# A change to a kernel

A Trainium2 kernel in raw Bass. Each change is traced through the code before it is run; then its result is given, and at the end why.

## The inputs

From the reference program:

~~~python
kernel_name = 'mk_macaron_d1_jaxref_r8_b98d78'
_drawn_inputs = setup_inputs
def setup_inputs(seed: int=0):
    np.random.seed(seed)
    _w = jnp.asarray
    def _L0_attn_setup():
        import jax, jax.numpy as jnp
        import numpy as np
        B, N, D = (2, 256, 128)
        H = 16
        HD = D // H
        NEG = -1e+30
        key = jax.random.key(seed)
        ks = jax.random.split(key, 6)
        s = 0.02
        return {'x': jax.random.normal(ks[0], (B, N, D), dtype=jnp.float32), 'Wq': jax.random.normal(ks[1], (D, D), dtype=jnp.float32) * s, 'Wk': jax.random.normal(ks[2], (D, D), dtype=jnp.float32) * s, 'Wv': jax.random.normal(ks[3], (D, D), dtype=jnp.float32) * s, 'Wo': jax.random.normal(ks[4], (D, D), dtype=jnp.float32) * s, 'Wf': jax.random.normal(ks[5], (D, H), dtype=jnp.float32) * s}
    _L0_attn_in = _L0_attn_setup()
    def _L0_ffn_setup():
        import jax, jax.numpy as jnp
        import numpy as np
        TOP_K = 2
        key = jax.random.key(seed)
        k1, k2, k3 = jax.random.split(key, 3)
        B, S, H, E = (4, 256, 128, 8)
        hidden_states = jax.random.normal(k1, (B, S, H), dtype=jnp.float32)
        Wg = jax.random.normal(k2, (H, E), dtype=jnp.float32) * H ** (-0.5)
        We = jax.random.normal(k3, (E, H, H), dtype=jnp.float32) * H ** (-0.5)
        be = jnp.zeros((E, H), dtype=jnp.float32)
        return {'hidden_states': hidden_states, 'Wg': Wg, 'We': We, 'be': be}
    _L0_ffn_in = _L0_ffn_setup()
    _d = {'L0_attn_x': _L0_attn_in['x'], 'L0_attn_Wq': _L0_attn_in['Wq'], 'L0_attn_Wk': _L0_attn_in['Wk'], 'L0_attn_Wv': _L0_attn_in['Wv'], 'L0_attn_Wo': _L0_attn_in['Wo'], 'L0_attn_Wf': _L0_attn_in['Wf'], 'L0_ffn_Wg': _L0_ffn_in['Wg'], 'L0_ffn_We': _L0_ffn_in['We'], 'L0_ffn_be': _L0_ffn_in['be']}
    _x0 = _d['L0_attn_x']
    _d['L0_attn_x'] = jax.random.normal(jax.random.fold_in(jax.random.key(seed), 1), (16, 256, 128), dtype=_x0.dtype)
    del _x0
    return _d
def setup_inputs(seed=0):
    import zlib
    import numpy as np
    out = dict(_drawn_inputs(seed))
    spreads = {'L0_ffn_be': (0.0, 0.1)}
    factors = {'L0_attn_Wq': 8.0, 'L0_attn_Wk': 8.0, 'L0_attn_Wf': 7.049}
    for name, (base, spread) in spreads.items():
        noise = np.random.default_rng([zlib.crc32(name.encode()), seed]).standard_normal(out[name].shape)
        drawn = base * np.exp(spread * noise) if base else spread * noise
        out[name] = jnp.asarray(drawn.astype(out[name].dtype))
    for name, factor in factors.items():
        out[name] = (out[name] * factor).astype(out[name].dtype)
    return out
~~~

## The kernel

This version passes the check below. Parts that the changes do not touch are left out, as marked.

~~~python
import concourse.bass as bass
from concourse import mybir
from contextlib import ExitStack
FP32 = mybir.dt.float32
FP32R = mybir.dt.float32r
BF16 = mybir.dt.bfloat16
U32 = mybir.dt.uint32
ALU = mybir.AluOpType
ACT = mybir.ActivationFunctionType
AX = mybir.AxisListType
P = 128
EPS = 1e-5
BANK = 512
def at_least(eng, sem, value):
    if isinstance(value, int) and value <= 0:
        return
    eng.wait_ge(sem, value)
def wait_apart(eng, sem, value, counted):
    eng.wait_ge(sem, value)
    eng.sem_inc(counted, 1)
def run_steps(eng, step, first, last, body, unroll, after=None):
    lo, hi = body
    for i in range(first, lo):
        step(i, i)
        if after is not None:
            after(i)
    with eng.Fori(0, (hi - lo) // unroll) as k:
        for part in range(unroll):
            step(k * unroll + (lo + part), lo + part)
    for i in range(hi, last):
        step(i, i)
def run_layers(eng, moe1, attention, moe2, groups, seqs, after=None):
    def moe_steps(part, first, last, after=None):
        run_steps(eng, lambda i, s: [part(i, s, k) for k in range(4)], first, last, (2, groups - 2), 2, after)
    def beside(order, i_attention, moe, i_moe):
        for at, which in enumerate(order):
            done = order[:at].count(which)
            if which == "a":
                attention(i_attention, i_attention, done)
            else:
                moe(i_moe, i_moe, done)
    moe_steps(moe1, -2, groups - 2, after)
# ... lines 43 to 49 left out
def constants(nc, ctx, w, c):
    sem = lambda name: ctx.enter_context(nc.semaphore(name))
# ... lines 52 to 54 left out
    E, D = c["E"], P
    def load_weights(sp):
        sp.dma_start(c["we"][:, :, :], w["We"].rearrange("e h d -> h e d")).then_inc(experts_in, 16)
        sp.dma_start(c["wg"][:, :], w["Wg"]).then_inc(experts_in, 16)
    def load_rest(sp):
        sp.wait_ge(zeroed, 1)
        for part in range(3):
            for q in range(4):
                row = 32 * part + q * E
                sp.dma_start(c["bias"][row:row + E, q * D:(q + 1) * D], w["be"]).then_inc(bias_in, 16)
        for name in ("Wq", "Wk", "Wv", "Wf"):
            sp.dma_start(c[name][:, :], w[name]).then_inc(small_in, 16)
        for half in range(2):
            sp.dma_start(c["Wo"][half * 64:(half + 1) * 64, :],
                         w["Wo"].rearrange("(g v r) d -> v g r d", g=4, v=2)[half]).then_inc(small_in, 16)
    def make(pool):
        nc.gpsimd.memset(c["minus_half"][:, :], -0.5).then_inc(pool_made, 1)
        nc.gpsimd.memset(c["ident"][:, :], 0.0).then_inc(filled, 1)
        nc.gpsimd.memset(c["bias"][:, :], 0.0).then_inc(zeroed, 1)
        pool.wait_ge(filled, 1)
        nc.gpsimd.affine_select(out=c["ident"][:, :], in_=c["ident"][:, :], compare_op=ALU.not_equal, fill=1.0,
                                base=0, pattern=[[-1, P]], channel_multiplier=1).then_inc(filled, 1)
        nc.gpsimd.iota(c["expert_no"][:, :], pattern=[[1, E]], base=0, channel_multiplier=0,
                       allow_small_or_imprecise_dtypes=True).then_inc(pool_made, 1)
        pool.wait_ge(pool_made, 2)
    def split_high(act):
        nc.scalar.preload_act_table_set("natural_log_exp_and_others")
        act.wait_ge(experts_in, 16 * 2)
        nc.scalar.activation(c["we_hi"][:, :], c["we"][:, :, :].rearrange("p e d -> p (e d)"), ACT.Copy).then_inc(split_hi, 1)
        nc.scalar.activation(c["wg_hi"][:, :], c["wg"][:, :], ACT.Copy).then_inc(split_hi, 1)
    def split_low(dve):
        dve.wait_ge(split_hi, 2)
        nc.vector.tensor_tensor(c["wg_lo"][:, :], c["wg"][:, :], c["wg_hi"][:, :].bitcast(FP32), ALU.subtract)
        nc.vector.tensor_tensor(c["we_lo"][:, :], c["we"][:, :, :].rearrange("p e d -> p (e d)"),
                                c["we_hi"][:, :].bitcast(FP32), ALU.subtract).then_inc(weights_split, 1)
        dve.wait_ge(pool_made, 2)
    def split_bias(dve):
        dve.wait_ge(bias_in, 16 * 12)
        nc.vector.tensor_copy(c["bias_split"][:, :], c["bias"][:, :]).then_inc(bias_hi, 1)
        dve.wait_ge(bias_hi, 1)
        nc.vector.tensor_tensor(c["bias_split"][64:96, :], c["bias"][64:96, :],
                                c["bias_split"][64:96, :].bitcast(FP32), ALU.subtract).then_inc(bias_hi, 1)
# ... lines 97 to 99 left out
def moe_tiles(nc, ctx, E, Q, D):
    sb = lambda name, shape, dt: ctx.enter_context(nc.sbuf_tensor("m_" + name, shape, dt))
# ... lines 102 to 127 left out
def moe_layer(nc, ctx, c, made, tiles, banks, x_all, tag, x_dram=None, out_dram=None, before=None):
    E, Q, G = c["E"], 4, x_all.shape[1] // 4
    D = P
    sem = lambda name: ctx.enter_context(nc.semaphore(tag + name))
# ... lines 132 to 152 left out
    CH = 8
    def load_group(sp, g):
        at_least(sp, x_in, g * 16)
        sp.dma_start(x_all[:, bass.ds(g * Q, Q), :],
                     x_dram[bass.ds(g * (Q * P), Q * P), :].rearrange("(q p) d -> p q d", p=P)).then_inc(x_in, 16)
    def store(sp):
        with sp.Fori(0, G) as g:
            sp.wait_ge(upper_used, g * Q + Q)
            sp.dma_start(out_dram[bass.ds(g * (Q * P), Q * P), :].rearrange("(q p) d -> p q d", p=P),
                         x_all[:, bass.ds(g * Q, Q), :]).then_inc(stored, 16)
        sp.wait_ge(stored, 16 * G)
    def gpsimd(pool):
        def add_upper(i, q):
            t = i * Q + q
            pool.wait_ge(high_used, t + 1)
            nc.gpsimd.tensor_tensor(pair[:, q % 2], scaled[:, q % 2, 0:2], scaled[:, q % 2, 2:4],
                                    ALU.add).then_inc(pair_done, 1)
            pool.wait_ge(pair_done, t + 1)
            at_least(pool, upper_used, t - 1)
            nc.gpsimd.tensor_tensor(upper[:, q % 2], pair[:, q % 2, 0], pair[:, q % 2, 1],
                                    ALU.add).then_inc(upper_done, 1)
        def rstd_of(n, b):
            wait_apart(pool, mom_done, n, pool_waited)
            nc.gpsimd.tensor_scalar(var_eps[:, b], moments[:, b, :, 1], EPS, None, ALU.add).then_inc(eps_done, 1)
            nc.gpsimd.tensor_scalar(neg_mean[:, b], moments[:, b, :, 0], -1.0, None, ALU.mult).then_inc(neg_done, 1)
            pool.wait_ge(eps_done, n)
            nc.gpsimd.tensor_tensor(rstd[:, b], var_eps[:, b], c["minus_half"][:, 0:Q],
                                    ALU.pow).then_inc(rstd_done, 1)
            pool.wait_ge(neg_done, n)
            pool.wait_ge(rstd_done, n)
            nc.gpsimd.tensor_tensor(shift[:, b], neg_mean[:, b], rstd[:, b], ALU.mult).then_inc(shift_done, 1)
        def part(i, s, q):
            N, B, b, n = s + 2 < G, 0 <= s, s % 2, i + 3
            if B:
                add_upper(i, q)
            if q == 0 and N and not (x_dram is not None and s == -1):
                rstd_of(n, b)
            if q == 0 and x_dram is not None and s == -2:
                rstd_of(2, 1)
        return part
    def scalar(act):
        def experts(i, s, q):
            t = i * Q + q
            act.wait_ge(y_ready, t + 1)
            at_least(act, pair_done, t - 1)
            for j in range(4):
                last = nc.scalar.activation(scaled[:, q % 2, j], y_high[q % 2][:, j * D:(j + 1) * D], ACT.Copy,
                                            scale=gates[:, s % 2, q, 4 + j:5 + j])
            last.then_inc(high_used, 1)
        def exp_gap(i):
            act.wait_ge(chain, (i + 1) * CH + 2)
            nc.scalar.activation(egap[:, :], gap[:, :], ACT.Exp).then_inc(egap_ready, 1)
        def part(i, s, q):
            b, n = s % 2, i + 3
            N, A, B = s + 2 < G, -1 <= s and s + 1 < G, 0 <= s
# ... lines 208 to 226 left out
    def vector(dve):
# ... lines 228 to 230 left out
        def expert(i, s, q, j):
            t = i * Q + q
            if j == 0:
                dve.wait_ge(y_ready, t + 1)
            else:
                dve.wait_ge(low_chain, t * 4 + j)
            nc.vector.scalar_tensor_tensor(out=lower[:, q % 2, j], in0=y_low[q % 2][:, j * D:(j + 1) * D],
                                           scalar=gates[:, s % 2, q, j:j + 1],
                                           in1=tile(t) if j == 0 else lower[:, q % 2, j - 1],
                                           op0=ALU.mult, op1=ALU.add).then_inc(low_chain, 1)
        def finish(t, q):
            dve.wait_ge(upper_done, t + 1)
            dve.wait_ge(low_chain, t * 4 + 4)
            nc.vector.tensor_tensor(tile(t), lower[:, q % 2, 3], upper[:, q % 2], ALU.add).then_inc(upper_used, 1)
        def after_link(n, k):
            dve.wait_ge(chain, (n - 1) * CH + k)
        def first_groups():
            for g in range(2):
                dve.wait_ge(x_in, (g + 1) * 16)
                for k in range(Q):
                    last = nc.vector.bn_stats(stats[:, k], tile(g * Q + k))
                last.then_inc(stat_done, 1)
                dve.wait_ge(stat_done, g + 1)
                for k in range(Q):
                    last = nc.vector.bn_aggr(moments[:, g, k], stats[:, k])
                last.then_inc(mom_done, 1)
                dve.wait_ge(mom_done, g + 1)
        def part(i, s, q):
            N, A, B = s + 2 < G, -1 <= s and s + 1 < G, 0 <= s
# ... lines 260 to 267 left out
            if q == 0 and N and not early:
                if x_dram is not None:
                    dve.wait_ge(x_in, m * 16)
                else:
                    dve.wait_ge(before["x_done"], 2 * m)
                for k in range(Q):
# ... lines 274 to 293 left out
            if q == 2 and A:
# ... lines 295 to 297 left out
                dve.wait_ge(egap_ready, n)
                nc.vector.tensor_scalar(denom[:, :], egap[:, :], 2.0, 2.0, ALU.mult, ALU.add).then_inc(chain, 1)
            if q == 3 and A:
                after_link(n, 6)
# ... lines 302 to 326 left out
            if q == 2 and A:
                after_link(n, 4)
                nc.vector.tensor_tensor(g12[:, 1], egap[:, :], g12[:, 0], ALU.mult).then_inc(chain, 1)
            if B:
                expert(i, s, q, 3)
            if q == 2 and A:
                after_link(n, 5)
                nc.vector.tensor_tensor(hot[:, :, :, :], hot[:, :, :, :],
                                        g12[:, :, :].unsqueeze(3).broadcast_to([P, 2, Q, E]), ALU.mult).then_inc(chain, 1)
            if q == 3 and s == G - 1:
                finish(G * Q - 1, 1)
        return part
    def tensor(pe):
        def experts(i, s, q):
            t = i * Q + q
            b = s % 2
            at_least(pe, low_chain, (t - 1) * 4)
            at_least(pe, high_used, t - 1)
            hi, lo = xt_hi[:, b, q * P:(q + 1) * P], xt_lo[:, b, q * P:(q + 1) * P]
            H = 4 * D
            for k, (x_part, w_part) in enumerate(((hi, c["we_hi"]), (hi, c["we_lo"]), (lo, c["we_hi"]))):
                nc.tensor.matmul(y_low[q % 2][:, :], x_part, w_part[:, 0:H], start=k == 0, stop=k == 2)
                last = nc.tensor.matmul(y_high[q % 2][:, :], x_part, w_part[:, H:2 * H], start=k == 0, stop=k == 2)
            last.then_inc(y_ready, 1)
        def part(i, s, q):
            a, n = (s + 1) % 2, i + 2
            N, A, B = s + 2 < G, -1 <= s and s + 1 < G, 0 <= s
# ... lines 354 to 381 left out
            if q == 3 and N:
                pe.wait_ge(xn_done, i + 3)
                if B:
                    pe.wait_ge(bias_added, i + 1)
                else:
                    at_least(pe, lo_ready, n)
                for k in range(Q):
# ... lines 389 to 393 left out
def attention_layer(nc, ctx, c, made, banks, x_all, S_LEN, before):
    H, D = c["H"], P
    NSEQ = x_all.shape[1] // 2
    HD = D // H
    NG, NU = 4, H // 4
    HW = 16
    ROWS = 3 * HD + 2
    KR = NG * ROWS
    KM = KR + 2
    KD = KM + 3
    SCALE = float(HD) ** -0.5
    N = S_LEN
    sb = lambda name, shape, dt: ctx.enter_context(nc.sbuf_tensor("a_" + name, shape, dt))
    sem = lambda name: ctx.enter_context(nc.semaphore("a_" + name))
    stats = sb("stats", [P, 2, 6], FP32)
    moments = sb("moments", [P, 2, 2], FP32)
    var_eps = sb("var_eps", [P, 2], FP32)
    rstd = sb("rstd", [P, 2], FP32)
    xn = sb("xn", [P, 2, D], FP32)
    xt = sb("xt", [P, N], FP32)
    f = sb("f", [H, N], FP32)
    neg_abs = sb("neg_abs", [H, N], FP32)
    exp_f = sb("exp_f", [H, N], FP32)
    log_f = sb("log_f", [H, N], FP32)
    log_sig = sb("log_sig", [H, N], FP32)
    neg_c = sb("neg_c", [H, N], FP32)
    c_parts = sb("c_parts", [H, 2, N], FP32R)
    wq_dgu = sb("wq_dgu", [P, D], FP32)
    wk_dgu = sb("wk_dgu", [P, D], FP32)
    ones_row = sb("ones_row", [H, N], FP32)
    zero_row = sb("zero_row", [P, N], FP32)
    ones_r = sb("ones_r", [2, NU * N], FP32R)
    q_parts = sb("q_parts", [P, 2, N], FP32R)
    k_parts = sb("k_parts", [P, 2, N], FP32R)
    q_rows = [sb(f"q_rows{b}", [KD, H, N], FP32R) for b in range(3)]
    k_rows = [sb(f"k_rows{b}", [KD, NU, N], FP32R) for b in range(3)]
    q_dense = sb("q_dense", [KR, NU, P], FP32R)
    k_heads = sb("k_heads", [KR, H, P], FP32R)
    v_sb = [sb(f"v{b}", [P, 2 * H // 2, 3, HW], FP32) for b in range(3)]
    neg_max = sb("neg_max", [P, 2, H], FP32)
    max_parts = sb("max_parts", [P, 2, 2, H], FP32R)
    max_t = [sb(f"max_t{t}", [2 * H, P], FP32R) for t in range(2)]
    weights = [sb(f"weights{n}", [P, 8, P], FP32) for n in range(6)]
    out_t = sb("out_t", [P, 2, 2 * P], FP32)
    recip = sb("recip", [P, 2, H], FP32)
    attn = sb("attn", [P, 2, H, HD], FP32)
    attn_t = sb("attn_t", [P, N], FP32)
    ident16 = sb("ident16", [P, P], BF16)
    mask16 = sb("mask16", [P, 4, P], BF16)
    later_q = sb("later_q", [3, 2, P], FP32)
    later_k = sb("later_k", [3, 2, P], FP32)
    score_bank = banks[0:2]
    wt_bank = banks[2:4]
    out_bank = banks[4:6]
    side_bank = banks[6]
    proj_bank = banks[7]
    q_ps, k_ps = proj_bank[:, 0:N], proj_bank[:, N:2 * N]
    set_up, zeroed, ones_in, v_zeroed = sem("set_up"), sem("zeroed"), sem("ones_in"), sem("v_zeroed")
    stat_done, mom_done, eps_done = sem("stat_done"), sem("mom_done"), sem("eps_done")
    rstd_done, xn_done = sem("rstd_done"), sem("xn_done")
    xt_ready, xt_copied = sem("xt_ready"), sem("xt_copied")
    f_ready, f_copied, neg_abs_done = sem("f_ready"), sem("f_copied"), sem("neg_abs_done")
    exp_done, log_done, log_sig_done = sem("exp_done"), sem("log_done"), sem("log_sig_done")
    c_done, c_hi_done, c_lo_done = sem("c_done"), sem("c_hi_done"), sem("c_lo_done")
    qk_ready, qk_hi_done, qk_lo_done = sem("qk_ready"), sem("qk_hi_done"), sem("qk_lo_done")
    v_ready, v_copied = sem("v_ready"), sem("v_copied")
    rows_in, direct_in, dense_set = sem("rows_in"), sem("direct_in"), sem("dense_set")
    scores_ready, max_done = sem("scores_ready"), sem("max_done")
    max_hi_done, max_split = sem("max_hi_done"), sem("max_split")
    max_t_ready, max_copied = sem("max_t_ready"), sem("max_copied")
    max_in = [sem("max_in0"), sem("max_in1")]
    wt_ready, wt_exp, wt_causal, av_done = sem("wt_ready"), sem("wt_exp"), sem("wt_causal"), sem("av_done")
    later_set, zero_set = sem("later_set"), sem("zero_set")
    out_copied, turned_ready = sem("out_copied"), sem("turned_ready")
    recip_done, attn_done = sem("recip_done"), sem("attn_done")
    attn_t_ready, attn_t_copied = sem("attn_t_ready"), sem("attn_t_copied")
    proj_ready, proj_added = sem("proj_ready"), sem("proj_added")
    dve_waited, sp_waited, pool_waited = sem("dve_waited"), sem("sp_waited"), sem("pool_waited")
    k_stored, q_stored, c_stored, w_ordered = sem("k_stored"), sem("q_stored"), sem("c_stored"), sem("w_ordered")
    LOADS = NG + 1
    raw = lambda tile: tile[(slice(None),) * len(tile.shape)].bitcast(FP32)
    q_dram = nc.dram_tensor("q_stage", (3, 3 * HD, NG, NU, N), FP32, kind="Internal").ap()
    k_dram = nc.dram_tensor("k_stage", (3, ROWS, NG, NU, N), FP32, kind="Internal").ap()
    f_part = lambda s: 2 if s >= 0 else 3
    def constant_rows(sp):
        sp.wait_ge(zeroed, 4)
        ones = ones_r[:, :].bitcast(FP32).rearrange("r (u n) -> r u n", u=NU)
        for b in range(3):
            for g in range(NG):
                sp.dma_start(raw(q_rows[b])[NG * 3 * HD + g:KR:NG, NU * g:NU * (g + 1), :], ones).then_inc(ones_in, 16)
            sp.dma_start(raw(k_rows[b])[KR:KM, :, :], ones).then_inc(ones_in, 16)
        sp.wait_ge(dense_set, 2)
        sp.wait_ge(later_set, 5)
        for b in range(3):
            sp.dma_start(raw(q_rows[b])[KM:KD, :, :], later_q[:, :, :].rearrange("a t n -> a (t n)").unsqueeze(1)
                         .broadcast_to([3, H, N])).then_inc(ones_in, 16)
            sp.dma_start(raw(k_rows[b])[KM:KD, :, :], later_k[:, :, :].rearrange("a t n -> a (t n)").unsqueeze(1)
                         .broadcast_to([3, NU, N])).then_inc(ones_in, 16)
    def sync(sp):
        def step(i, s):
            if 0 <= s + 1 < NSEQ:
                b, n = (s + 1) % 3, i + 2
                if 0 <= s:
                    wait_apart(sp, scores_ready, i * 12 + 1, sp_waited)
                at_least(sp, wt_ready, (i - 1) * 12)
                sp.wait_ge(q_stored, n * 16 * 3)
                def load_direct():
                    sp.dma_start(raw(q_dense)[0:NG * 3 * HD, :, :],
                                 q_dram[b, :, :, :, 0:P].rearrange("r g u n -> (r g) u n")).then_inc(direct_in, 16)
                    sp.wait_ge(k_stored, n * 16 * 3)
                    sp.wait_ge(c_stored, n * 16 * 2)
                    for g in range(NG):
                        sp.dma_start(raw(k_heads)[g:KR:NG, NU * g:NU * (g + 1), :],
                                     k_dram[b, :, g, :, 0:P]).then_inc(direct_in, 16)
                if s < 0:
                    load_direct()
                for g in range(NG):
                    sp.dma_start(raw(q_rows[b])[g:NG * 3 * HD:NG, NU * g:NU * (g + 1), :],
                                 q_dram[b, :, g]).then_inc(rows_in, 16)
                wait_apart(sp, k_stored, n * 16 * 3, sp_waited)
                sp.wait_ge(c_stored, n * 16 * 2)
                sp.dma_start(raw(k_rows[b])[0:KR, :, :], k_dram[b].rearrange("r g u n -> (r g) u n")).then_inc(rows_in, 16)
                if 0 <= s:
                    sp.wait_ge(scores_ready, i * 12 + 4)
                    load_direct()
            if 0 <= s + 2 < NSEQ:
                b, n = (s + 2) % 3, i + 3
                sp.wait_ge(qk_lo_done, n * 2)
                for r, part in enumerate((0, 1, 0)):
                    sp.dma_start(k_dram[b, r * HD:(r + 1) * HD].rearrange("d g u n -> (d g u) n"),
                                 raw(k_parts)[:, part, :]).then_inc(k_stored, 16)
                for r, part in enumerate((0, 0, 1)):
                    sp.dma_start(q_dram[b, r * HD:(r + 1) * HD].rearrange("d g u n -> (d g u) n"),
                                 raw(q_parts)[:, part, :]).then_inc(q_stored, 16)
                sp.wait_ge(c_lo_done, n)
                for part in range(2):
                    sp.dma_start(k_dram[b, 3 * HD + part].rearrange("g u n -> (g u) n"), raw(c_parts)[:, part, :]).then_inc(c_stored, 16)
        run_steps(sp, step, -2, NSEQ + 2, (2, 2 + (NSEQ - 4) // 3 * 3), 3)
    def set_up_rows(pool, b):
        nc.gpsimd.memset(q_rows[b][:, :, :].bitcast(U32), 0).then_inc(zeroed, 1)
    def zero_rows(act, b):
        act.wait_ge(zero_set, 1)
        nc.scalar.activation(q_rows[b][:, :, :], zero_row[0:KD, :].unsqueeze(1).broadcast_to([KD, H, N]),
                             ACT.Copy).then_inc(zeroed, 1)
    def set_up_zero(pool):
        nc.gpsimd.memset(zero_row[:, :], 0.0).then_inc(zero_set, 1)
    def set_up_dense(pool):
        nc.gpsimd.memset(raw(q_dense), 1.0).then_inc(dense_set, 1)
        nc.gpsimd.memset(k_heads[:, :, :].bitcast(U32), 0).then_inc(dense_set, 1)
    def set_up_columns(pool):
        for b in range(3):
            nc.gpsimd.memset(v_sb[b][:, :, :, :], 0.0).then_inc(v_zeroed, 1)
            pool.wait_ge(v_zeroed, b + 1)
            nc.gpsimd.memset(v_sb[b][:, :, 0:3:2, HD:HD + 1], 1.0)
    def set_up_masks(pool):
        nc.gpsimd.memset(ones_r[:, :].bitcast(FP32), 1.0).then_inc(zeroed, 1)
        nc.gpsimd.memset(ones_row[:, :], 1.0)
        nc.gpsimd.memset(ident16[:, :], 0.0)
        nc.gpsimd.memset(later_q[:, :, :], 0.0).then_inc(later_set, 1)
        nc.gpsimd.memset(later_k[:, :, :], 1.0).then_inc(later_set, 1)
        nc.gpsimd.memset(mask16[:, :, :], 0.0).then_inc(set_up, 1)
        pool.wait_ge(set_up, 1)
        nc.gpsimd.affine_select(out=ident16[:, :], in_=ident16[:, :], compare_op=ALU.not_equal, fill=1.0,
                                base=0, pattern=[[-1, P]], channel_multiplier=1)
        pool.wait_ge(later_set, 2)
        nc.gpsimd.affine_select(out=later_q[:, :, :], in_=later_q[:, :, :], compare_op=ALU.is_ge, fill=-1e30,
                                base=-32, pattern=[[0, 2], [1, P]], channel_multiplier=-32).then_inc(later_set, 1)
        nc.gpsimd.affine_select(out=later_k[:, :, :], in_=later_k[:, :, :], compare_op=ALU.is_ge, fill=0.0,
                                base=-32, pattern=[[0, 2], [1, P]], channel_multiplier=-32).then_inc(later_set, 1)
        pool.wait_ge(later_set, 4)
        nc.gpsimd.affine_select(out=later_k[:, :, :], in_=later_k[:, :, :], compare_op=ALU.is_ge, fill=0.0,
                                base=63, pattern=[[0, 2], [-1, P]], channel_multiplier=32).then_inc(later_set, 1)
        nc.gpsimd.affine_select(out=mask16[:, :, :], in_=mask16[:, :, :], compare_op=ALU.is_ge, fill=-1e30,
                                base=0, pattern=[[0, 4], [-1, P]], channel_multiplier=1).then_inc(set_up, 1)
        pool.wait_ge(set_up, 2)
    def gpsimd(pool):
        def causal(i, s, k):
            wait_apart(pool, wt_exp, i * 12 + 2 * k + 2, pool_waited)
            heads = slice(0, 8) if k < 2 else slice(4, 8)
            diagonal = weights[k][:, heads, :]
            nc.gpsimd.affine_select(out=diagonal, in_=diagonal, compare_op=ALU.is_ge, fill=0.0, base=0,
                                    pattern=[[0, heads.stop - heads.start], [1, P]],
                                    channel_multiplier=-1).then_inc(wt_causal, 1)
        def rstd_of(n):
            pool.wait_ge(eps_done, n)
            nc.gpsimd.tensor_tensor(rstd[:, :], var_eps[:, :], c["minus_half"][:, 0:2], ALU.pow).then_inc(rstd_done, 1)
        def split_max(i, s, t):
            wait_apart(pool, max_done, i * 12 + (12 if t else 4), pool_waited)
            nc.gpsimd.tensor_tensor(max_parts[:, t, 0], neg_max[:, t], zero_row[:, 0:H], ALU.add).then_inc(max_hi_done, 1)
            pool.wait_ge(max_hi_done, i * 2 + t + 1)
            nc.gpsimd.tensor_tensor(max_parts[:, t, 1], neg_max[:, t], max_parts[:, t, 0].bitcast(FP32),
                                    ALU.subtract).then_inc(max_split, 1)
        def part(i, s, j):
            if j == 2 and 0 <= s < NSEQ:
                split_max(i, s, 0)
            if j == 5 and 0 <= s < NSEQ:
                split_max(i, s, 1)
            if 0 <= s - 1 < NSEQ:
                causal(i - 1, s - 1, j)
            if s == -2 and j == 0:
                rstd_of(i + 3)
            if j == 3 and 0 <= s + 3 < NSEQ:
                rstd_of(i + 4)
            if j == 5 and 0 <= s + 2 < NSEQ:
                n = i + 3
                pool.wait_ge(c_done, n)
                at_least(pool, c_stored, (n - 1) * 16 * 2)
                nc.gpsimd.tensor_tensor(c_parts[:, 0], neg_c[:, :], zero_row[0:H, :], ALU.add).then_inc(c_hi_done, 1)
                pool.wait_ge(c_hi_done, n)
                nc.gpsimd.tensor_tensor(c_parts[:, 1], neg_c[:, :], c_parts[:, 0].bitcast(FP32), ALU.subtract).then_inc(c_lo_done, 1)
        return part
    def order_columns(act):
        act.wait_ge(made["small_in"], 16 * 6)
        for ordered, name in ((wq_dgu, "Wq"), (wk_dgu, "Wk")):
            nc.scalar.activation(ordered[:, :].rearrange("p (d g u) -> p d g u", g=NG, u=NU),
                                 c[name][:, :].rearrange("p (g u d) -> p d g u", g=NG, u=NU), ACT.Copy).then_inc(w_ordered, 1)
    def scalar(act):
        def copy_max(i, s, t):
            act.wait_ge(max_t_ready, i * 2 + t + 1)
            at_least(act, max_in[t], i * 16 * 2)
            nc.scalar.activation(max_t[t][:, :], side_bank[0:2 * H, 0:P], ACT.Copy).then_inc(max_copied, 1)
        def send_max(i, s, t):
            act.wait_ge(max_copied, i * 2 + t + 1)
            for k in range(2):
                act.dma_start(raw(q_rows[s % 3])[KR + k:KR + k + 1, :, t * P:(t + 1) * P],
                              raw(max_t[t])[k * H:(k + 1) * H, :]).then_inc(max_in[t], 16)
        def exp(i, s, n):
            act.wait_ge(wt_ready, i * 12 + n + 1)
            if n % 2 == 0:
                at_least(act, av_done, i * 6 + n // 2 - 5)
            half = 4 * (n % 2)
            nc.scalar.activation(weights[n // 2][:, half:half + 4, :].rearrange("p h n -> p (h n)"),
                                 wt_bank[n % 2][:, :], ACT.Exp).then_inc(wt_exp, 1)
        def copy_out(i, s, t):
            act.wait_ge(av_done, i * 6 + (6 if t else 2))
            nc.scalar.activation(out_t[:, t], out_bank[t][:, 0:2 * P], ACT.Copy).then_inc(out_copied, 1)
        def part(i, s, j):
            S, X, T = 0 <= s < NSEQ, 0 <= s - 1 < NSEQ, 0 <= s - 2 < NSEQ
            V, F, n = 0 <= s + 1 < NSEQ, 0 <= s + 2 < NSEQ, i + 3
            if j == 0 and X:
                copy_max(i - 1, s - 1, 1)
            if j == 2 and V:
                act.wait_ge(v_ready, i + 2)
                at_least(act, av_done, (i - 1) * 6)
                nc.scalar.activation(v_sb[(s + 1) % 3][:, :, 0:3:2, 0:HD],
                                     side_bank[:, 0:2 * D].rearrange("p (n w d) -> p n w d", w=2, d=HD),
                                     ACT.Copy).then_inc(v_copied, 1)
            if j == 3 and S:
                copy_max(i, s, 0)
            if j == f_part(s) + (1 if s >= 0 else 0) and F:
                act.wait_ge(f_ready, n)
                nc.scalar.activation(f[:, :], proj_bank[0:H, 0:N], ACT.Copy).then_inc(f_copied, 1)
            if j == f_part(s) + 2 and F:
                act.wait_ge(qk_ready, n)
                at_least(act, q_stored, (n - 1) * 16 * 3)
                at_least(act, k_stored, (n - 1) * 16 * 3)
                nc.scalar.activation(q_parts[:, 0, :], q_ps, ACT.Copy, scale=SCALE)
                nc.scalar.activation(k_parts[:, 0, :], k_ps, ACT.Copy).then_inc(qk_hi_done, 1)
            if j == 2 and F:
                act.wait_ge(xt_ready, n)
                nc.scalar.activation(xt[:, :], proj_bank[:, 0:N], ACT.Copy).then_inc(xt_copied, 1)
            if X:
                exp(i - 1, s - 1, 2 * j)
            if j == 0 and X:
                send_max(i - 1, s - 1, 1)
            if j == 3 and S:
                send_max(i, s, 0)
            if X:
                exp(i - 1, s - 1, 2 * j + 1)
            if j == 4 and X:
                copy_out(i - 1, s - 1, 0)
            if j == 2 and T:
                copy_out(i - 2, s - 2, 1)
            if j == f_part(s) + 2 and F:
                act.wait_ge(neg_abs_done, n)
                nc.scalar.activation(exp_f[:, :], neg_abs[:, :], ACT.Exp).then_inc(exp_done, 1)
                act.wait_ge(exp_done, n)
                nc.scalar.activation(log_f[:, :], exp_f[:, :], ACT.Ln, bias=1.0).then_inc(log_done, 1)
            if j == 4 and T:
                act.wait_ge(attn_t_ready, i - 1)
                nc.scalar.activation(attn_t[:, :], side_bank[:, 0:N], ACT.Copy).then_inc(attn_t_copied, 1)
        return part
    def vector(dve):
        def tile(t):
            return x_all[:, bass.ds(t, 1), :].rearrange("p a d -> p (a d)")
        def row_max(i, s, p):
            dve.wait_ge(scores_ready, i * 12 + p + 1)
            t, heads = (0, slice(p, H, NU)) if p < 4 else (1, slice(2 * (p - 4), 2 * (p - 3)))
            nc.vector.tensor_reduce(neg_max[:, t, heads],
                                    score_bank[p % 2][:, :].rearrange("p (h n) -> p h n", n=(t + 1) * P),
                                    AX.X, ALU.max, negate=True).then_inc(max_done, 1)
        def statistics(q, n):
            for t in range(2):
                last = nc.vector.bn_stats(stats[:, t], tile(q * 2 + t))
            last.then_inc(stat_done, 1)
            wait_apart(dve, stat_done, n, dve_waited)
            for t in range(2):
                last = nc.vector.bn_aggr(moments[:, t], stats[:, t])
            last.then_inc(mom_done, 1)
            dve.wait_ge(mom_done, n)
            nc.vector.tensor_scalar(var_eps[:, :], moments[:, :, 1], EPS, None, ALU.add).then_inc(eps_done, 1)
        def normalised(q, n):
            dve.wait_ge(rstd_done, n)
            for t in range(2):
                last = nc.vector.tensor_scalar(xn[:, t], tile(q * 2 + t), moments[:, t, 0:1], rstd[:, t:t + 1],
                                               ALU.subtract, ALU.mult)
            last.then_inc(xn_done, 1)
        def normalise(i, s, t):
            dve.wait_ge(turned_ready, i * 2 + t + 1)
            out = out_bank[t][:, 0:2 * P].rearrange("p (n r) -> p n r", r=HW)
            nc.vector.reciprocal(recip[:, t], out[:, :, HD]).then_inc(recip_done, 1)
            dve.wait_ge(recip_done, i * 2 + t + 1)
            nc.vector.tensor_tensor(attn[:, t], out[:, :, 0:HD],
                                    recip[:, t].unsqueeze(2).broadcast_to([P, H, HD]), ALU.mult).then_inc(attn_done, 1)
        def part(i, s, j):
            S, X, T, F = 0 <= s < NSEQ, 0 <= s - 1 < NSEQ, 0 <= s - 2 < NSEQ, 0 <= s + 2 < NSEQ
            n = i + 3
            if S:
                row_max(i, s, 2 * j)
            if S:
                row_max(i, s, 2 * j + 1)
            if s == -2 and j == 0:
                dve.wait_ge(before["tiles_done"], 2)
                statistics(i + 2, n)
            if s == -2 and j == 1:
                normalised(i + 2, n)
            if j == 3 and 0 <= s + 3 < NSEQ:
                if s <= 0:
                    dve.wait_ge(before["tiles_done"], 2 * (s + 4) if s < 0 else 2 * NSEQ)
                statistics(i + 3, n + 1)
            if j == f_part(s) + 1 and F:
                dve.wait_ge(f_copied, n)
                nc.vector.scalar_tensor_tensor(out=neg_abs[:, :], in0=f[:, :], scalar=-1.0, in1=f[:, :],
                                               op0=ALU.mult, op1=ALU.min).then_inc(neg_abs_done, 1)
            if j == 4 and 0 <= s + 3 < NSEQ:
                wait_apart(dve, xt_ready, n, dve_waited)
                normalised(i + 3, n + 1)
            if j == 3 and T:
                normalise(i - 2, s - 2, 1)
            if j == f_part(s) + 2 and F:
                dve.wait_ge(qk_hi_done, n)
                nc.vector.scalar_tensor_tensor(out=q_parts[:, 1, :], in0=q_ps, scalar=SCALE,
                                               in1=q_parts[:, 0, :].bitcast(FP32), op0=ALU.mult, op1=ALU.subtract).then_inc(qk_lo_done, 1)
                nc.vector.tensor_tensor(k_parts[:, 1, :], k_ps, k_parts[:, 0, :].bitcast(FP32),
                                        ALU.subtract).then_inc(qk_lo_done, 1)
            if j == 5 and F:
                dve.wait_ge(log_done, n)
                nc.vector.scalar_tensor_tensor(out=log_sig[:, :], in0=f[:, :], scalar=0.0, in1=log_f[:, :],
                                               op0=ALU.min, op1=ALU.subtract).then_inc(log_sig_done, 1)
                dve.wait_ge(log_sig_done, n)
                at_least(dve, c_lo_done, n - 1)
                nc.vector.tensor_tensor_scan(neg_c[:, :], ones_row[:, :], log_sig[:, :], 0.0,
                                             ALU.mult, ALU.subtract).then_inc(c_done, 1)
            if j == 5 and X:
                normalise(i - 1, s - 1, 0)
            if j == 5 and T:
                dve.wait_ge(proj_ready, i - 1)
                pair = x_all[:, bass.ds((i - 2) * 2, 2), :].rearrange("p t d -> p (t d)")
                nc.vector.tensor_tensor(pair, pair, side_bank[:, 0:2 * D], ALU.add).then_inc(proj_added, 1)
        return part
    def tensor(pe):
        def scores(i, s, p):
            at_least(pe, max_done, i * 12 + p - 1)
            b, bank = s % 3, score_bank[p % 2]
            t, heads = (0, 4) if p < 4 else (1, 2)
            keys = (t + 1) * P
            if t == 0:
                nc.tensor.matmul(bank[:, :], q_dense[:, p, :], k_heads[:, p:H:NU, :], start=True, stop=False,
                                 skip_group_check=True)
            else:
                for n in range(heads):
                    h = 2 * (p - 4) + n
                    nc.tensor.matmul(bank[:, n * keys:(n + 1) * keys], q_rows[b][0:KR, h, P:N],
                                     k_rows[b][0:KR, h % NU, :], start=n == 0, stop=False, skip_group_check=True)
            own = bank[:, :].rearrange("p (h n) -> p h n", h=heads)[:, :, keys - P:keys]
            nc.tensor.matmul(own, ident16[:, :], mask16[:, 0:heads, :], start=False, stop=True,
                             skip_group_check=True).then_inc(scores_ready, 1)
        def turned_scores(i, s, n):
            if n == 0:
                pe.wait_ge(max_in[0], (i + 1) * 16 * 2)
            if n == 4:
                pe.wait_ge(max_in[1], (i + 1) * 16 * 2)
            at_least(pe, wt_exp, i * 12 + n - 1)
            b, bank = s % 3, wt_bank[n % 2]
            t, u, jt = (0, n, 0) if n < 4 else (1, (n - 4) // 2, n % 2)
            rows = KD if jt == t else KM
            nc.tensor.matmul(bank[:, :], k_rows[b][0:rows, u, jt * P:(jt + 1) * P],
                             q_rows[b][0:rows, u:H:NU, t * P:(t + 1) * P], start=True, stop=True).then_inc(wt_ready, 1)
        def times_v(i, s, k):
            pe.wait_ge(wt_exp, i * 12 + 2 * k + 2)
            pe.wait_ge(wt_causal, i * 6 + k + 1)
            if k == 0:
                at_least(pe, attn_done, i * 2 - 1)
            if k == 2:
                at_least(pe, attn_done, i * 2)
            b, w = s % 3, weights[k]
            for half in range(2):
                for g in range(NG):
                    u, t, jt = (2 * k + half, 0, 0) if k < 2 else (k - 2, 1, half)
                    last = nc.tensor.matmul(out_bank[t][32 * g:32 * (g + 1), u // 2 * P:(u // 2 + 1) * P],
                                            v_sb[b][:, jt * H // 2 + 2 * g + u // 2, u % 2:u % 2 + 2, :].rearrange("p a c -> p (a c)"),
                                            w[:, 4 * half + g, :], start=jt == 0 and u == 0, stop=jt == t and u % 2 == 1,
                                            skip_group_check=True)
            last.then_inc(av_done, 1)
        def turn_out(i, s, t):
            pe.wait_ge(out_copied, i * 2 + t + 1)
            for u in range(2):
                last = nc.tensor.transpose(out_bank[t][:, u * P:(u + 1) * P], out_t[:, t, u * P:(u + 1) * P], c["ident"][:, :])
            last.then_inc(turned_ready, 1)
        def turn_max(i, s, t):
            pe.wait_ge(max_split, i * 2 + t + 1)
            nc.tensor.transpose(side_bank[0:2 * H, 0:P], max_parts[:, t].rearrange("p k h -> p (k h)").bitcast(FP32),
                                c["ident"][:, :]).then_inc(max_t_ready, 1)
        def part(i, s, j):
            S, X, T = 0 <= s < NSEQ, 0 <= s - 1 < NSEQ, 0 <= s - 2 < NSEQ
            V, F, n = 0 <= s + 1 < NSEQ, 0 <= s + 2 < NSEQ, i + 3
            if s == -2 and j == 0:
                pe.wait_ge(w_ordered, 2)
            if s == 0 and j == 0:
                pe.wait_ge(set_up, 2)
                pe.wait_ge(ones_in, 16 * 3 * (NG + 3))
                pe.wait_ge(before["low_chain"], 4 * (2 * NSEQ - 1))
                pe.wait_ge(before["high_used"], 2 * NSEQ - 1)
            if j == 0 and S:
                pe.wait_ge(rows_in, (i + 1) * 16 * LOADS)
                pe.wait_ge(direct_in, (i + 1) * 16 * (NG + 1))
            if S:
                scores(i, s, 2 * j)
                scores(i, s, 2 * j + 1)
            if j == 0 and X:
                pe.wait_ge(max_copied, (i - 1) * 2 + 1)
                at_least(pe, proj_added, i - 2)
                turn_max(i - 1, s - 1, 1)
            if j == 1 and V:
                if X:
                    pe.wait_ge(max_copied, i * 2)
                else:
                    at_least(pe, v_copied, i + 1)
                for t in range(2):
                    last = nc.tensor.matmul(side_bank[:, t * D:(t + 1) * D], xt[:, t * P:(t + 1) * P], c["Wv"][:, :],
                                            start=True, stop=True)
                last.then_inc(v_ready, 1)
            if j == 2 and F:
                at_least(pe, qk_lo_done, (n - 1) * 2)
                pe.wait_ge(xn_done, n)
                for t in range(2):
                    last = nc.tensor.transpose(proj_bank[:, t * P:(t + 1) * P], xn[:, t], c["ident"][:, :])
                last.then_inc(xt_ready, 1)
            if j == 3 and S:
                if V:
                    pe.wait_ge(v_copied, i + 2)
                else:
                    pe.wait_ge(max_copied, i * 2)
                turn_max(i, s, 0)
            if X:
                turned_scores(i - 1, s - 1, 2 * j)
                turned_scores(i - 1, s - 1, 2 * j + 1)
            if j == 3 and T:
                turn_out(i - 2, s - 2, 1)
            if j == 5 and X:
                turn_out(i - 1, s - 1, 0)
            if j == 4 and T:
                if S:
                    pe.wait_ge(max_copied, i * 2 + 1)
                elif X:
                    pe.wait_ge(max_copied, i * 2)
                else:
                    pe.wait_ge(proj_added, i - 2)
                pe.wait_ge(attn_done, (i - 1) * 2)
                for t in range(2):
                    last = nc.tensor.transpose(side_bank[:, t * P:(t + 1) * P],
                                               attn[:, t].rearrange("p h d -> p (h d)"), c["ident"][:, :])
                last.then_inc(attn_t_ready, 1)
            if j == 5 and T:
                pe.wait_ge(attn_t_copied, i - 1)
                for t in range(2):
                    last = nc.tensor.matmul(side_bank[:, t * D:(t + 1) * D], attn_t[:, t * P:(t + 1) * P], c["Wo"][:, :],
                                            start=True, stop=True)
                last.then_inc(proj_ready, 1)
            if j == 1 and T:
                times_v(i - 2, s - 2, 4)
                times_v(i - 2, s - 2, 5)
            if (j == 3 or j == 5) and X:
                times_v(i - 1, s - 1, j - 3)
                times_v(i - 1, s - 1, j - 2)
            if j == f_part(s) and F:
                pe.wait_ge(xt_copied, n)
                nc.tensor.matmul(proj_bank[0:H, 0:N], c["Wf"][:, :], xt[:, :], start=True, stop=True).then_inc(f_ready, 1)
            if j == f_part(s) + 1 and F:
                pe.wait_ge(f_copied, n)
                nc.tensor.matmul(q_ps, wq_dgu[:, :], xt[:, :], start=True, stop=True)
                nc.tensor.matmul(k_ps, wk_dgu[:, :], xt[:, :], start=True, stop=True).then_inc(qk_ready, 1)
        return part
    return dict(constant_rows=constant_rows, sync=sync, set_up_rows=set_up_rows, zero_rows=zero_rows, set_up_zero=set_up_zero, set_up_dense=set_up_dense,
                set_up_columns=set_up_columns, set_up_masks=set_up_masks,
                order_columns=order_columns, gpsimd=gpsimd, scalar=scalar, vector=vector, tensor=tensor,
                x_done=proj_added, attn_done=attn_done, wt_exp=wt_exp)
def program(nc, x, Wq, Wk, Wv, Wo, Wf, Wg, We, be, out):
    B, N, D = x.shape
    H, E = Wf.shape[1], Wg.shape[1]
    T = B * N // P
    x_rows = x.rearrange("b n d -> (b n) d")
    out_rows = out.rearrange("b n d -> (b n) d")
    with ExitStack() as ctx:
        sb = lambda name, shape, dt: ctx.enter_context(nc.sbuf_tensor(name, shape, dt))
        banks = [ctx.enter_context(nc.psum_tensor(f"bank{i}", [P, BANK], FP32)) for i in range(8)]
        x_all = sb("x_all", [P, T, D], FP32)
        c = {
            "E": E, "H": H,
            "we": sb("we", [P, E, D], FP32), "wg": sb("wg", [P, E], FP32),
            "Wq": sb("wq", [P, D], FP32), "Wk": sb("wk", [P, D], FP32), "Wv": sb("wv", [P, D], FP32),
            "Wo": sb("wo", [P, D], FP32), "Wf": sb("wf", [P, H], FP32),
            "we_hi": sb("we_hi", [P, E * D], FP32R), "we_lo": sb("we_lo", [P, E * D], FP32R),
            "wg_hi": sb("wg_hi", [P, E], FP32R), "wg_lo": sb("wg_lo", [P, E], FP32R),
            "bias": sb("bias", [96, 4 * D], FP32), "bias_split": sb("bias_split", [96, 4 * D], FP32R),
            "ident": sb("ident", [P, P], FP32), "expert_no": sb("expert_no", [P, E], FP32),
            "minus_half": sb("minus_half", [P, 4], FP32),
        }
        w = {"Wq": Wq, "Wk": Wk, "Wv": Wv, "Wo": Wo, "Wf": Wf, "Wg": Wg, "We": We, "be": be}
        made = constants(nc, ctx, w, c)
        Q, G = 4, T // 4
        tiles = moe_tiles(nc, ctx, E, Q, D)
        moe1 = moe_layer(nc, ctx, c, made, tiles, banks, x_all, "m1_", x_dram=x_rows)
# ... lines 917 to 921 left out
        def _(sp):
            moe1["load_group"](sp, 0)
            made["load_weights"](sp)
            moe1["load_group"](sp, 1)
            made["load_rest"](sp)
            with sp.Fori(2, G) as g:
                moe1["load_group"](sp, g)
            attention["constant_rows"](sp)
            attention["sync"](sp)
            moe2["store"](sp)
        @block.gpsimd
        def _(pool):
            made["make"](pool)
            attention["set_up_zero"](pool)
            attention["set_up_rows"](pool, 0)
            def after(i):
                if i == -2:
                    attention["set_up_rows"](pool, 1)
                    attention["set_up_columns"](pool)
                    attention["set_up_dense"](pool)
                if i == -1:
                    attention["set_up_masks"](pool)
            run_layers(pool, moe1["gpsimd"](pool), attention["gpsimd"](pool), moe2["gpsimd"](pool), G, B, after)
        @block.scalar
        def _(act):
            made["split_high"](act)
            def after(i):
                if i == -2:
                    attention["zero_rows"](act, 2)
                if i == -1:
                    attention["order_columns"](act)
            run_layers(act, moe1["scalar"](act), attention["scalar"](act), moe2["scalar"](act), G, B, after)
        @block.vector
        def _(dve):
            run_layers(dve, moe1["vector"](dve), attention["vector"](dve), moe2["vector"](dve), G, B)
        @block.tensor
        def _(pe):
            run_layers(pe, moe1["tensor"](pe), attention["tensor"](pe), moe2["tensor"](pe), G, B)
_INS = ["L0_attn_x", "L0_attn_Wq", "L0_attn_Wk", "L0_attn_Wv", "L0_attn_Wo", "L0_attn_Wf",
        "L0_ffn_Wg", "L0_ffn_We", "L0_ffn_be"]
def kernel(**inputs):
# ... lines 963 to 968 left out
    for name in _INS:
        a = _np.ascontiguousarray(inputs[name])
        arrays[f"in_{name}"] = a
        args.append(nc.dram_tensor(f"in_{name}", a.shape, _mybir.dt.from_np(a.dtype), kind="ExternalInput").ap())
    x = arrays["in_L0_attn_x"]
    args.append(nc.dram_tensor("out_x", x.shape, _mybir.dt.from_np(x.dtype), kind="ExternalOutput").ap())
# ... lines 975 to 978 left out
~~~

## The check

Each version is built for the chip and then run in the instruction-level simulator with its race detector on. The run must end, and the outputs must be finite and agree with the reference within bounds. A version can fail by a data race, a semaphore race, a deadlock, NaN or inf, wrong values, a read of memory that it has not written, or a refusal by the build. The simulator fills memory that was never written with NaN and refuses most reads of bytes that still belong to an earlier tile.

## Change 1, to the kernel above

~~~diff
--- before.py
+++ after.py
@@ -494,28 +494,24 @@
             if 0 <= s + 1 < NSEQ:
                 b, n = (s + 1) % 3, i + 2
                 if 0 <= s:
-                    wait_apart(sp, scores_ready, i * 12 + 1, sp_waited)
+                    wait_apart(sp, scores_ready, i * 12 + 4, sp_waited)
                 at_least(sp, wt_ready, (i - 1) * 12)
                 sp.wait_ge(q_stored, n * 16 * 3)
                 def load_direct():
                     sp.dma_start(raw(q_dense)[0:NG * 3 * HD, :, :],
                                  q_dram[b, :, :, :, 0:P].rearrange("r g u n -> (r g) u n")).then_inc(direct_in, 16)
-                    sp.wait_ge(k_stored, n * 16 * 3)
+                    wait_apart(sp, k_stored, n * 16 * 3, sp_waited)
                     sp.wait_ge(c_stored, n * 16 * 2)
                     for g in range(NG):
                         sp.dma_start(raw(k_heads)[g:KR:NG, NU * g:NU * (g + 1), :],
                                      k_dram[b, :, g, :, 0:P]).then_inc(direct_in, 16)
-                if s < 0:
-                    load_direct()
+                load_direct()
+                if 0 <= s:
+                    sp.wait_ge(scores_ready, i * 12 + 5)
                 for g in range(NG):
                     sp.dma_start(raw(q_rows[b])[g:NG * 3 * HD:NG, NU * g:NU * (g + 1), :],
                                  q_dram[b, :, g]).then_inc(rows_in, 16)
-                wait_apart(sp, k_stored, n * 16 * 3, sp_waited)
-                sp.wait_ge(c_stored, n * 16 * 2)
                 sp.dma_start(raw(k_rows[b])[0:KR, :, :], k_dram[b].rearrange("r g u n -> (r g) u n")).then_inc(rows_in, 16)
-                if 0 <= s:
-                    sp.wait_ge(scores_ready, i * 12 + 4)
-                    load_direct()
             if 0 <= s + 2 < NSEQ:
                 b, n = (s + 2) % 3, i + 3
                 sp.wait_ge(qk_lo_done, n * 2)
@@ -717,14 +713,14 @@
                 statistics(i + 2, n)
             if s == -2 and j == 1:
                 normalised(i + 2, n)
+            if j == f_part(s) + (1 if s >= 0 else 0) and F:
+                dve.wait_ge(f_copied, n)
+                nc.vector.scalar_tensor_tensor(out=neg_abs[:, :], in0=f[:, :], scalar=-1.0, in1=f[:, :],
+                                               op0=ALU.mult, op1=ALU.min).then_inc(neg_abs_done, 1)
             if j == 3 and 0 <= s + 3 < NSEQ:
                 if s <= 0:
                     dve.wait_ge(before["tiles_done"], 2 * (s + 4) if s < 0 else 2 * NSEQ)
                 statistics(i + 3, n + 1)
-            if j == f_part(s) + 1 and F:
-                dve.wait_ge(f_copied, n)
-                nc.vector.scalar_tensor_tensor(out=neg_abs[:, :], in0=f[:, :], scalar=-1.0, in1=f[:, :],
-                                               op0=ALU.mult, op1=ALU.min).then_inc(neg_abs_done, 1)
             if j == 4 and 0 <= s + 3 < NSEQ:
                 wait_apart(dve, xt_ready, n, dve_waited)
                 normalised(i + 3, n + 1)
@@ -815,8 +811,9 @@
                 pe.wait_ge(before["low_chain"], 4 * (2 * NSEQ - 1))
                 pe.wait_ge(before["high_used"], 2 * NSEQ - 1)
             if j == 0 and S:
+                pe.wait_ge(direct_in, (i + 1) * 16 * (NG + 1))
+            if j == 2 and S:
                 pe.wait_ge(rows_in, (i + 1) * 16 * LOADS)
-                pe.wait_ge(direct_in, (i + 1) * 16 * (NG + 1))
             if S:
                 scores(i, s, 2 * j)
                 scores(i, s, 2 * j + 1)
~~~

### Trace

1. The hunks, in order.
 - Hunk 1 (`sync`): the top wait on `scores_ready` goes from `i * 12 + 1` to `i * 12 + 4`. `load_direct` (`q_dense`, `k_heads`, `direct_in`) runs first on every trip. A wait for `i * 12 + 5` precedes the row loads (`q_rows`, `k_rows`, `rows_in`). The separate `k_stored`/`c_stored` waits go; those inside `load_direct` remain, the `k_stored` one as `wait_apart`.
 - Hunk 2 (`vector`): the `neg_abs` block moves above `statistics`; its slot becomes `f_part(s) + (1 if s >= 0 else 0)`.
 - Hunk 3 (`tensor`): `direct_in` is still waited at j = 0; `rows_in` is now waited at j = 2.

2. Does any matmul read rows before the new `rows_in` wait? At j = 0 and 1, `scores` runs p = 0..3 on the `t == 0` branch, which reads `q_dense[:, p, :]` and `k_heads[:, p:H:NU, :]` only. The first read of sequence i's `q_rows[b]` is p = 4, at j = 2, and the new wait stands before `if S: scores(...)`. `turned_scores(i - 1, ...)` reads sequence i-1's rows, whose wait PE passed in the previous step at j = 2. At s = 0 there is no X. No read comes early.

3. Counts. `rows_in` gets NG loads of q plus one of k, 5 x 16 = 80 = 16 * LOADS. `direct_in` gets 1 + 4 DMAs, 80 = 16 * (NG + 1). At s = 0 PE waits for 80 on each, supplied by SP step -1. At s = 7 it waits for 640, from SP steps -1 to 6. At s = 15 it waits for 1280, from step 14. SP issues no loads at s = 15, because `s + 1 < NSEQ` is false. These agree with the code.

4. Is the direct load ordered against the earlier readers? At SP step i it overwrites `q_dense` and `k_heads`, read by p = 0..3 of sequence i. The last of these is followed by p = 3's mask matmul, whose increment makes the count 12i + 4. The Trainium skill's TensorE page states that matmuls complete in program order, so the wait for 12i + 4 covers all four reads. At s = -1 there are no earlier matmul reads, and `constant_rows` has waited for `dense_set` 2. Ordered.

5. Row loads overwrite slot (s + 1) % 3, which held sequence s-2. Its last readers are `turned_scores` of sequence i-2, counted to (i-1) * 12 on `wt_ready`, and `at_least(sp, wt_ready, (i - 1) * 12)` remains. At i = 2 it asks for 12, sequence 0 complete, and the slot is 0. The rows written are 0..95 of `q_rows`; 96..103 hold ones, and `send_max` writes 104 and 105. `k_rows` takes 0..103 under the same guard.

6. Did the row loads lose their producer waits? `q_stored` at n * 48 is at the top. The removed `k_stored` n * 48 and `c_stored` n * 32 waits have twins inside `load_direct`, which now runs on every loading trip before the k row load. At i = 0, n = 2: 96, 96 and 64, covering the stores of steps -2 and -1. Every store issued so far is counted, so no partial sum of a later DMA can fill a wait.

7. Could two batches mix on `rows_in` or `direct_in`? The skill's DMA page warns that DMAs in flight sharing a semaphore can satisfy a wait early. The next `direct_in` batch starts after 12i + 4, hence after PE passed its j = 0 wait for all the previous ones. The next `rows_in` batch starts after PE's j = 2 wait: the count 12i + 5 comes from p = 4, which follows that wait. That is exactly the added `sp.wait_ge(scores_ready, i * 12 + 5)`. With 12i + 4 alone it would be open; as written it closes.

8. DRAM staging slots. Step s writes slot (s + 2) % 3, last read for sequence s-1. Its loads were issued at SP step s-2 and were awaited by PE in step s-1, at j = 0 and j = 2. SP at step s has waited for `scores_ready` 12i + 4, from PE step s, later than both. At s = 13, the last store, sequence 12's loads were awaited in PE step 12. Ordered.

9. Can SP's later loads make a cycle? At step i SP needs p = 4 of sequence i, which needs rows issued at SP step i-1 and `max_done` 12i + 3, from DVE j <= 1. ACT at step i waits for `q_stored` and `k_stored` (i + 2) * 48, and Pool for `c_stored` (i + 2) * 32; all were issued at SP step i-1. SP's own store waits on `qk_lo_done` and `c_lo_done` come after its loads, and are met at j = 4 and j = 5 of the same step. Of the loads in SP's steps, the first PE p = 4 needs only step -1's. No edge returns.

10. The `neg_abs` slot. For s >= 0 it is 2 + 1 = 3, as before; for s < 0 it moves from 4 to 3. ACT copies `f` at j = 3 in both cases; PE makes it at j = 2 or j = 3. At s = -2, PE's j = 3 matmul needs `xt_copied` 1, from ACT j = 2, from PE's transpose at j = 2, from `normalised` at DVE j = 1. At s = -1 it needs `xn_done` 2, done at step -2 j = 4, and `qk_lo_done` 2, done at step -2 j = 5. None needs the `statistics` now behind it. For s >= 0, ACT's `copy_max(i, s, 0)` precedes the copy and needs `max_done` 12i + 4, from DVE j = 1. PE's scores 6 and 7 need at most 12i + 6, from DVE j = 2.

11. The interleaving with the MoE parts: `beside` calls parts in one `order` per engine, but the order string and parts of the MoE engines are left out. The printed MoE waits on DVE (`low_chain` at (t-1) * 4, `chain`) point to earlier work; nothing printed makes PE's attention part 3 await a later DVE part.

12. Data around the move. `neg_abs` was last read by `exp_f` of the previous step, which DVE has passed through `log_done` at j = 5. `f` is read after `f_copied` n, and both inputs are the same SBUF tile, one start quadrant. `statistics` still rewrites `moments` and `var_eps` after the previous `normalised`, which waited for `rstd_done`, and `normalised` at j = 4 follows it. The xn guard `xt_ready` n is unchanged. The earlier DVE wait takes away no ordering used later.

13. Weighing: no new operand, tile or PSUM access appears. The riskiest new access is the row load refilling `q_rows`/`k_rows` on a shared `rows_in` after PE's wait moved to j = 2; `sp.wait_ge(scores_ready, i * 12 + 5)` orders it. The remaining doubt is the unseen interleaving for the earlier `f_copied` wait at s < 0. The forecast is a pass.

Verdict before the run: it passes the check (chance of passing: 90 in 100).

### Result

The version passed the check. It also gave the right result on a Trainium2 chip.

## Why change 1 passed

A near version failed with a semaphore race:

~~~text
SemaphoreRace: SP (I-164) increments semaphore 163:a_rows_in from 80 to 96 and is not ordered after PE (I-5632)'s wait for it >= 80, which can be met by SP (I-143) (incremented it to 16), SP (I-144) (incremented it to 32), SP (I-145) (incremented it to 48), SP (I-146) (incremented it to 64), SP (I-150) (incremented it to 80) and also by SP (I-144) (incremented it to 32), SP (I-145) (incremented it to 48), SP (I-146) (incremented it to 64), SP (I-150) (incremented it to 80) and this update: on hardware the wait may pass after either.
~~~

From that version to this one:

~~~diff
--- before.py
+++ after.py
@@ -495,5 +495,5 @@
                 b, n = (s + 1) % 3, i + 2
                 if 0 <= s:
-                    wait_apart(sp, scores_ready, i * 12 + 1, sp_waited)
+                    wait_apart(sp, scores_ready, i * 12 + 4, sp_waited)
                 at_least(sp, wt_ready, (i - 1) * 12)
                 sp.wait_ge(q_stored, n * 16 * 3)
@@ -501,20 +501,16 @@
                     sp.dma_start(raw(q_dense)[0:NG * 3 * HD, :, :],
                                  q_dram[b, :, :, :, 0:P].rearrange("r g u n -> (r g) u n")).then_inc(direct_in, 16)
-                    sp.wait_ge(k_stored, n * 16 * 3)
+                    wait_apart(sp, k_stored, n * 16 * 3, sp_waited)
                     sp.wait_ge(c_stored, n * 16 * 2)
                     for g in range(NG):
                         sp.dma_start(raw(k_heads)[g:KR:NG, NU * g:NU * (g + 1), :],
                                      k_dram[b, :, g, :, 0:P]).then_inc(direct_in, 16)
-                if s < 0:
-                    load_direct()
+                load_direct()
+                if 0 <= s:
+                    sp.wait_ge(scores_ready, i * 12 + 5)
                 for g in range(NG):
                     sp.dma_start(raw(q_rows[b])[g:NG * 3 * HD:NG, NU * g:NU * (g + 1), :],
                                  q_dram[b, :, g]).then_inc(rows_in, 16)
-                wait_apart(sp, k_stored, n * 16 * 3, sp_waited)
-                sp.wait_ge(c_stored, n * 16 * 2)
                 sp.dma_start(raw(k_rows[b])[0:KR, :, :], k_dram[b].rearrange("r g u n -> (r g) u n")).then_inc(rows_in, 16)
-                if 0 <= s:
-                    sp.wait_ge(scores_ready, i * 12 + 4)
-                    load_direct()
             if 0 <= s + 2 < NSEQ:
                 b, n = (s + 2) % 3, i + 3
~~~

The easiest place to break was `rows_in`. The change moves PE's `pe.wait_ge(rows_in, (i + 1) * 16 * LOADS)` from j = 0 to j = 2, so the next batch of row loads may increment `rows_in` only after that later wait, or after the increments it counts.

`sp.wait_ge(scores_ready, i * 12 + 5)` ensures this. The count 12i + 5 comes from p = 4, which PE issues after its j = 2 wait.

The near version lacks that line. Its row loads follow `wait_apart(sp, scores_ready, i * 12 + 1, sp_waited)`, met by p = 0, two parts before the wait. In the message, I-143 to I-146 and I-150 are five increments, to 80: step -1's batch. I-164, from 80 to 96, is the sixth, so likely step 0's first `q_rows` load. PE's wait for 80 could then be met with I-164 in place of I-143.

In the kernel before the change, the `rows_in` wait stood at j = 0, before p = 0, so 12i + 1 was enough there.

The deciding rule lies behind the message: an increment that a wait does not count, but that could help meet it, must be ordered after that wait, or after the increments that the wait counts. In the near version I-164 is ordered after neither. The DMA page gives the reason: DMAs in flight that share a semaphore can fill its count early.

`load_direct` now runs first, so its top wait is 12i + 4: p = 3 is the last reader of `q_dense` and `k_heads`.

The trace in hindsight. The forecast was right, and step 7 decided it. It names `sp.wait_ge(scores_ready, i * 12 + 5)` and says of 12i + 4 alone "it would be open". The near run shows that fault with the still earlier 12i + 1; 12i + 4 alone was not run. Recounted: 80 per batch on both semaphores, 640 at s = 7, 1280 at s = 15, and the 96, 96 and 64 of step 6 all hold.

Step 11 rested on the left-out order of `beside`. The pass settles for the simulator that the earlier `f_copied` wait causes no deadlock there; the chip run also gave the right result.

To carry over. When a consumer's wait on a semaphore shared by successive DMA batches moves later, check that the producer's guard for the next batch counts an event the consumer issues after the moved wait, not merely one before it, or that the next batch is otherwise ordered after the increments that the wait counts.
